# A change to a kernel

A Trainium2 kernel in raw Bass. Each change is traced through the code before it is run; then its result is given, and at the end why.

## The inputs

The reference program's inputs, by name, type and shape:

~~~text
x: float32 [8, 128, 128]
ctx_1024: float32 [8, 128, 128]
mask_Bx1xSxS2_if1: int32 [8, 1, 128, 128]
mask_BxSx1_ff1: float32 [8, 128, 1]
L0_xattn_Wv: float32 [128, 128]
L0_xattn_bv: float32 [128]
L0_xattn_Wk: float32 [128, 128]
L0_xattn_bk: float32 [128]
L0_xattn_Wq: float32 [128, 128]
L0_xattn_bq: float32 [128]
L0_xattn_Wo: float32 [128, 128]
L0_xattn_bo: float32 [128]
L0_xattn_rel_emb: float32 [128, 128]
L0_ffn_clip_x: float32 [1]
L0_ffn_clip_down: float32 [1]
L0_ffn_w_gate: float32 [352, 128]
L0_ffn_w_up: float32 [352, 128]
L0_ffn_w_down: float32 [128, 352]
L1_xattn_wq_w: float32 [128, 128]
L1_xattn_wq_b: float32 [128]
L1_xattn_wk_w: float32 [128, 128]
L1_xattn_wk_b: float32 [128]
L1_xattn_wv_w: float32 [128, 128]
L1_xattn_wv_b: float32 [128]
L1_xattn_wo_w: float32 [128, 128]
L1_xattn_wo_b: float32 [128]
L1_ffn_wqkv: float32 [2, 128, 1536]
L1_ffn_q_scale: float32 [2, 64]
L1_ffn_k_scale: float32 [2, 64]
L1_ffn_wo: float32 [2, 512, 128]
L1_ffn_ln_g: float32 [2, 128]
L1_ffn_ln_b: float32 [2, 128]
L1_ffn_w1: float32 [2, 128, 682]
L1_ffn_b1: float32 [2, 682]
L1_ffn_w2: float32 [2, 341, 128]
L1_ffn_b2: float32 [2, 128]
~~~

## The kernel

This version passes the check below. Parts that the changes do not touch are left out, as marked.

~~~python
from contextlib import ExitStack
import numpy as np
import concourse.bass as bass
from concourse import mybir
F32 = mybir.dt.float32
BF16 = mybir.dt.bfloat16
I32 = mybir.dt.int32
ALU = mybir.AluOpType
ACT = mybir.ActivationFunctionType
AX = mybir.AxisListType
P = 128
NB = 8
T = NB * P
H, D = 16, 8
G, HG = 2, 8
LH, LD = 8, 64
# ... lines 17 to 30 left out
C_IDENT, C_SHIFT, C_BAND, C_ROWMASK, C_ROT, C_END = 0, 128, 256, 384, 392, 392 + 256
A_WQ, A_WK, A_WV, A_WO, A_BV, A_BO, A_BQK, A_REL, A_AM, A_END = 0, 256, 512, 640, 768, 896, 1024, 1028, 1028 + 512, 1548
# ... lines 33 to 48 left out
def constants():
# ... lines 50 to 59 left out
    base = ((half + np.float32(0.4 * LD)) / np.float32(1.4 * LD)).astype(np.float32)
# ... lines 61 to 63 left out
    sign = np.concatenate([-np.ones(32), np.ones(32)]).astype(np.float32)
# ... lines 65 to 67 left out
def build(nc, x_d, ctxT_d, maskT_d, const_d, l0_d, ffn0_d, l1_d, f_d, out_d):
    with ExitStack() as stack:
        def sb(name, shape, dt=F32):
            return stack.enter_context(nc.sbuf_tensor(name, [P, *shape], dt))
        sems = {}
        def sem(name):
            if name not in sems:
                sems[name] = stack.enter_context(nc.semaphore(name))
            return sems[name]
# ... lines 77 to 85 left out
        ident = const[:, C_IDENT:C_IDENT + P]
# ... lines 87 to 90 left out
        st3 = sb("st3", [3, G, T], BF16)
        stU, stW, stX = (st3[:, k, :, :] for k in range(3))
        rel3 = sb("rel3", [3, G, 256], BF16)
# ... lines 94 to 100 left out
        full = sb("full", [2 * G, T])
# ... lines 102 to 116 left out
        rstd = sb("rstd", [NB])
        w_x1 = rest[:, 0:B_END]
        V1 = st3[:, :, :, :].rearrange("p k g t -> p (k g t)").bitcast(F32)[:, 0:NB * H * (D + 1)]\
# ... lines 120 to 126 stand in the diff
        wdT = sb("wdT", [3, P], BF16)
        wsc = sb("wsc", [7])
        winv = sb("winv", [7])
# ... lines 130 to 140 left out
        lneg = sb("lneg", [2, LH])
        tabs = sb("tabs", [2, 2, 2, LD])
        ss = sb("ss", [2 * LH])
        lss = sb("lss", [2 * LH])
# ... lines 145 to 150 stand in the diff
            names = "abcd"[:len(shape)]
            v = base[:, at:at + size]
            return v if len(shape) == 1 else v.rearrange(f"p ({' '.join(names)}) -> p {' '.join(names)}",
                                                         **dict(zip(names, shape)))
        Z = view(zv[:, :], 0, NB, P)
        VP0 = zv[:, :]
        ps = stack.enter_context(nc.psum_tensor("ps", [P, 8, 512], F32))
# ... lines 158 to 160 left out
        HID0 = view(big, 0, 3, T)
        hq = view(big, 3072, 1536).bitcast(BF16).rearrange("p (a b) -> p a b", a=3)
        xq = view(big, 4608, 512).bitcast(BF16)
        silu = view(big, 5120, 2, 512)
        S1 = view(big, 0, 2, T)
        P1 = view(big, 2048, 2, T)
        HG_ = view(big, 4096, 3, T)
        gelu = view(big, 7168, 4, 256)
        blkf = blk[:, :, :, :, :].rearrange("p a b c d -> p (a b c d)").bitcast(F32)
        OA = full[:, 3, :].rearrange("p (j c) -> p j c", j=2)
        OU = full[:, 3, 0:512].rearrange("p (j c) -> p j c", j=2)
        PA = (view(blkf, 4096, HG, NB, P), view(big, 0, HG, NB, P))
        VPAD = view(blkf, 0, D + 1 + 2 * NB * H * (D + 1))
        kblk = view(blkf, 4096, HG, NB, P)
        R = view(blkf, 0, 2, T)
        SQ = view(blkf, 4096, T)
# ... lines 177 to 184 stand in the diff
        @block.sync
        def _(sp):
            sp.dma_start(X[:, :, :], x_d).then_inc(sem("x_in"), 16)
# ... lines 188 to 201 left out
        def _(pe):
            mm, tr = nc.tensor.matmul, nc.tensor.transpose
            def add(out, l, r, start=False):
                return mm(out, l, r, start=start, stop=False, skip_group_check=True)
            def transpose_norm(k):
                for n in range(NB):
                    pe.wait_ge(sem("y"), NB * k + n + 1)
                    i = tr(ps[:, 6 + n // 4, (n % 4) * P:(n % 4 + 1) * P], Y[:, n, :], ident)
                    if n % 4 == 3:
                        i.then_inc(sem("yT_ps"), 1)
            def project(wx, w, src, g, which):
                for c in range(2):
                    i = mm(ps[:, 2 * which + c, :], wx[:, w + P * g:w + P * (g + 1)],
                           src[:, 512 * c:512 * (c + 1)], start=True, stop=True)
                i.then_inc(sem("proj_ps"), 1)
            def second_keys(c):
                i = mm(ps[:, c, :], w_x1[:, B_WK:B_WK + P], ctxT[:, 512 * c:512 * (c + 1)], start=True, stop=True)
                if c == 1:
                    i.then_inc(sem("proj_ps"), 1)
            def values(a):
                for n in range(NB):
                    i = mm(ps[:, (6, 0)[a] + n // 4, (n % 4) * P:(n % 4 + 1) * P], ctxT[:, P * n:P * (n + 1)],
                           (w_x[:, A_WV:A_WV + P], w_x1[:, B_WV:B_WV + P])[a], start=(n % 4 == 0), stop=True, skip_group_check=True)
                i.then_inc(sem("v_ps"), 1)
            def turn_first_o(h):
                pe.wait_ge(sem("o_norm"), 3 + h)
                pe.wait_ge(sem("proj"), 5)
                for n in range(4 * h, 4 * h + 4):
                    i = tr(ps[:, h, (n % 4) * P:(n % 4 + 1) * P], O[:, n, :], ident)
                i.then_inc(sem("oT_ps"), 1)
            def project_first_o(h):
                pe.wait_ge(sem("oT"), 1 + h)
                for n in range(4 * h, 4 * h + 4):
                    i = mm(ps[:, 2 + h, (n % 4) * P:(n % 4 + 1) * P], OT[:, n, :], w_x[:, A_WO:A_WO + P],
                           start=(n % 4 == 0), stop=True, skip_group_check=True)
                i.then_inc(sem("wo_ps"), 1)
            def turn_second_o(h):
# ... lines 239 to 241 left out
                for n in range(4 * h, 4 * h + 4):
                    i = tr(ps[:, 7, (n % 4) * P:(n % 4 + 1) * P], O[:, n, :], ident)
# ... lines 244 to 336 left out
            pe.wait_ge(sem("expd"), G * NCH - 2)
# ... lines 338 to 356 left out
            mm(ps[:, 5, 192:192 + P], wsc[:, 6:7].to_broadcast([P, P]), ident, start=True, stop=True).then_inc(sem("wqT_ps"), 1)
# ... lines 358 to 364 left out
            def spread_max(k):
                pe.wait_ge(sem("pmax"), k + 1)
                mm(ps[:, 5, 0:P], pmax[:, k:k + 1].to_broadcast([P, P]), ident, start=True, stop=True).then_inc(sem("spread"), 1)
# ... lines 368 to 402 left out
            def scores1(n, c):
# ... lines 404 to 415 left out
                i.then_inc(sem("scores1"), 1)
            def turn1(u):
# ... lines 418 to 420 left out
                for c in range(2):
                    if u >= 1:
                        pe.wait_ge(sem("pt1"), 2 * (u - 1) + c + 1)
                    for j in range(4):
                        i = tr(ps[:, 4 + c, P * j:P * (j + 1)], S1[:, u % 2, P * (4 * c + j):P * (4 * c + j + 1)], ident)
                    i.then_inc(sem("turned1"), 1)
            def weigh1(u):
# ... lines 428 to 430 left out
                for h in range(HG):
# ... lines 432 to 435 left out
                    i = mm(ps[r:r + 2 * (D + 1), 6, P * c:P * (c + 1)], VPAD[:, at:at + 2 * (D + 1)],
                           P1[:, u % 2, P * h:P * (h + 1)],
                           start=(c == 0 and g == 0), stop=True, skip_group_check=True)
                i.then_inc(sem("weighed1"), 1)
            def turn_back(n):
# ... lines 441 to 447 left out
                for k in range(G):
                    i = tr(ps[:, 7, P * k:P * (k + 1)], OU[:, n % 2, P * k:P * (k + 1)], ident)
                i.then_inc(sem("o_back"), 1)
            def turn_first_z():
                pe.wait_ge(sem("o_norm"), 9)
                for n in range(4):
                    pe.wait_ge(sem("z_in"), n + 1)
                    i = tr(ps[:, 7, n * P:(n + 1) * P], Z[:, n, :], ident)
                i.then_inc(sem("zT_ps"), 1)
            def turn_second_z():
                pe.wait_ge(sem("lexp"), 2)
                for n in range(4, NB):
                    pe.wait_ge(sem("z_in"), n + 1)
                    i = tr(ps[:, 4, (n % 4) * P:(n % 4 + 1) * P], Z[:, n, :], ident)
                i.then_inc(sem("zT_ps"), 1)
            def turn_next_z(i, q):
                j = q % 4
                pe.wait_ge(sem("z_down"), q + 1)
                pe.wait_ge(sem("lexp"), 2 * i + 2)
                for n in range(2):
                    t = tr(ps[:, 4, P * n:P * (n + 1)], Z[:, 2 * j + n, :], ident)
                t.then_inc(sem("zT_ps"), 1)
            hidden_done = [0]
            def qkv(i, lo=0, hi=3):
                l, n = divmod(i, NB)
                pe.wait_ge(sem("zT"), n // 4 + 1 if l == 0 else 3 + n // 2)
                if i == 0:
                    pe.wait_ge(sem("less_max"), G * NB - 1 if hi == 2 else G * NB)
                else:
                    pe.wait_ge(sem("qkv_read"), i)
                    pe.wait_ge(sem("rotated"), i)
                if hidden_done[0]:
                    pe.wait_ge(sem("ghid"), 3 * hidden_done[0])
                for c in range(lo, hi):
                    m = mm(ps[:, c, :], hT[:, n, :], w_f[:, l, F_QKV + 512 * c:F_QKV + 512 * (c + 1)], start=True, stop=True)
                    if c >= 1:
                        m.then_inc(sem("qk_ps") if c == 1 else sem("v_tile_ps"), 1)
            def turn_qk(i):
                pe.wait_ge(sem("rope"), i + 1)
# ... lines 487 to 493 stand in the diff
                    for j in range(4):
                        t = tr(ps[:, 5 + c, P * j:P * (j + 1)], R[:, i % 2, P * (4 * c + j):P * (4 * c + j + 1)], ident)
                t.then_inc(sem("qkT_ps"), 1)
            def score(i):
                pe.wait_ge(sem("kT"), i + 1)
                if i >= 1:
                    pe.wait_ge(sem("lexp"), 2 * i)
                for c in range(2):
                    add(ps[:, 3 + c, :], ident_b[:, :],
                        band_b[:, :].rearrange("p (o k) -> p o k", o=1).to_broadcast([P, 4, P]), start=True)
                for h in range(LH):
# ... lines 505 to 521 stand in the diff
                m.then_inc(sem("lwo_ps"), 1)
            def turn_p(i):
# ... lines 524 to 541 stand in the diff
                pe.wait_ge(sem("z"), 2 * q + 2)
                pe.wait_ge(sem("lexp"), 2 * min(i + 1, 2 * NB))
                if i >= 2 * NB:
                    pe.wait_ge(sem("yT"), 6 + q)
                mm(ps[:, 3, 0:P].rearrange("p (n e) -> p n e", n=2), const[:, C_SHIFT:C_SHIFT + P],
                   Z[:, 2 * j:2 * j + 2, 64:128], start=True, stop=True).then_inc(sem("shift_ps"), 1)
            def turn_norm(i, q):
                j = q % 4
                pe.wait_ge(sem("lexp"), 2 * min(i + 1, 2 * NB))
                for n in range(2):
                    pe.wait_ge(sem("y"), 3 * NB + 2 * q + n + 1)
                    t = tr(ps[:, 3, P * n:P * (n + 1)], Y[:, 2 * j + n, :], ident)
                t.then_inc(sem("yT_ps"), 1)
            def hidden_third(q, t, first):
                l, j = divmod(q, 4)
                r = FT1[t]
                for m in range(2):
                    x = mm(ps[0:r, first + t, 256 * m:256 * (m + 1)],
                           w_f[:, l, F_W1 + HID * m + P * t:F_W1 + HID * m + P * t + r],
                           YT[:, 256 * j:256 * (j + 1)], start=(m == 0), stop=True, skip_group_check=True)
                x.then_inc(sem("w1_ps"), 1)
            def hidden_wait(i, q):
                pe.wait_ge(sem("yT"), 7 + q)
                pe.wait_ge(sem("rotated"), min(i + 3, 2 * NB))
# ... lines 566 to 569 left out
            def hidden(i, q):
                hidden_wait(i, q)
                for t in range(3):
                    hidden_third(q, t, 0)
            def last_hidden():
                pe.wait_ge(sem("yT"), 14)
                pe.wait_ge(sem("lo_norm"), 2 * NB)
                for t in range(3):
                    hidden_third(7, t, 4)
            def last_down():
                pe.wait_ge(sem("result"), 3)
                for t, r in enumerate(FT1):
                    pe.wait_ge(sem("ghid"), 22 + t)
                    for n in range(2):
                        m = mm(ps[:, 7, P * n:P * (n + 1)], HG_[0:r, t, P * (6 + n):P * (7 + n)],
                               w_f[0:r, 1, F_W2 + P * t:F_W2 + P * (t + 1)], start=(n == 0 and t == 0), stop=(t == 2),
                               skip_group_check=True)
                m.then_inc(sem("w2_ps"), 1)
            def down(i, q):
# ... lines 589 to 593 left out
                for n in range(2):
                    for t, r in enumerate(FT1):
                        m = mm(ps[:, 7, P * n:P * (n + 1)], HG_[0:r, t, P * (2 * j + n):P * (2 * j + n + 1)],
                               w_f[0:r, l, F_W2 + P * t:F_W2 + P * (t + 1)], start=(n == 0 and t == 0), stop=(t == 2),
                               skip_group_check=True)
# ... lines 599 to 602 left out
            scores1(0, 0)
            scores1(0, 1)
            queries1(1)
            for n in range(NB):
                if n + 1 < NB:
                    scores1(n + 1, 0)
# ... lines 609 to 620 left out
                if n + 1 < NB:
                    scores1(n + 1, 1)
# ... lines 623 to 641 left out
            for i in range(2 * NB):
# ... lines 643 to 654 left out
                if i >= 1:
                    if i >= 5 and i % 2 == 1:
                        q = (i - 5) // 2
# ... lines 658 to 664 stand in the diff
                if i == 0:
                    project_second_o(1)
                if i + 1 < 2 * NB:
# ... lines 668 to 670 left out
                        pe.wait_ge(sem("yT"), 7 + (i - 4) // 2)
                    if i == 1:
                        pe.wait_ge(sem("zT"), 2)
# ... lines 674 to 687 stand in the diff
            shift_tokens(17, 7)
            hidden_third(6, 1, 0)
            hidden_third(6, 2, 0)
# ... lines 691 to 696 left out
        def _(dve):
            v = nc.vector
            done = [0]
            def step(i):
                i.then_inc(sem("dve_steps"), 1)
                done[0] += 1
            def settle():
                dve.wait_ge(sem("dve_steps"), done[0])
# ... lines 705 to 707 left out
            def moments(k, src, lo, hi):
                for n in range(lo, hi):
                    step(v.bn_stats(stats[:, n, :], src[:, n, :]))
                settle()
                for n in range(lo, hi):
                    step(v.bn_aggr(mv[:, n, :], stats[:, n, :]))
                settle()
                v.tensor_scalar(ve[:, lo:hi], mv[:, lo:hi, 1], EPS, None, ALU.add).then_inc(sem("ln_var"), 1)
            def normalise(k, src, dst, name, lo, hi):
# ... lines 717 to 719 left out
                for n in range(lo, hi):
                    v.tensor_scalar(dst[:, n, :], src[:, n, :], mv[:, n, 0:1], rstd[:, n:n + 1],
                                    ALU.subtract, ALU.mult).then_inc(sem(name), 1)
            def newton(x, r, tmp, out):
                step(v.tensor_tensor(tmp[:, 0, :], r, r, ALU.mult))
                settle()
                step(v.scalar_tensor_tensor(tmp[:, 1, :], tmp[:, 0, :], -0.5, x, ALU.mult, ALU.mult))
                settle()
                step(v.scalar_tensor_tensor(out, tmp[:, 1, :], 1.5, r, ALU.add, ALU.mult))
                settle()
# ... lines 730 to 750 left out
            def set_ring(c):
# ... lines 752 to 755 left out
                v.tensor_tensor(ring[:, c % RING, :, :, :, 0:heads].rearrange("p b n q h -> p (b n) q h"),
                                src.to_broadcast([P, 2 * NB, QC, heads]),
                                keep[:, :, :, 0:heads].to_broadcast([P, 2 * NB, QC, heads]),
                                ALU.mult).then_inc(sem("ring"), 1)
            def take_values(a):
                dve.wait_ge(sem("v_ps"), a + 1)
                for c in range(2):
                    rows = VP0[:, D + 1:].rearrange("p (n h d) -> p n h d", n=NB, h=H)
                    i = v.tensor_tensor((rows, V1)[a][:, 4 * c:4 * c + 4, :, 0:D],
                                        ps[:, (6, 0)[a] + c, :].rearrange("p (n h d) -> p n h d", n=4, h=H),
                                        (w_x[:, A_BV:A_BV + P], w_x1[:, B_BV:B_BV + P])[a].rearrange("p (o h d) -> p o h d", o=1, h=H)
                                        .to_broadcast([P, 4, H, D]), ALU.add)
# ... lines 768 to 770 left out
            def divide(g, c):
# ... lines 772 to 776 left out
                step(v.reciprocal(halves, o[:, :, :, D]))
                settle()
                step(v.tensor_tensor(r, r, w_x[:, A_AM + 4 * c:A_AM + 4 * c + 4].rearrange("p (n o) -> p n o", o=1)
                                     .to_broadcast([P, 4, HG]), ALU.mult))
                settle()
                for k in range(2):
                    out = O[:, 4 * c:4 * c + 4, 64 * g:64 * (g + 1)].rearrange("p n (j k d) -> p n j k d", k=2, d=D)
                    i = v.tensor_tensor(out[:, :, :, k, :], o[:, :, k, 0:D].rearrange("p (n j) d -> p n j d", n=4),
                                        halves[:, :, k:k + 1].rearrange("p (n j) o -> p n j o", n=4).to_broadcast([P, 4, 4, D]),
                                        ALU.mult)
# ... lines 787 to 789 left out
            def add_projection(a, c):
# ... lines 791 to 793 left out
                v.tensor_tensor(x, ps[:, (2 + c, 7)[a], :].rearrange("p (n e) -> p n e", n=4), x, ALU.add)\
                    .then_inc(sem("res_added"), 1)
                dve.wait_ge(sem("res_added"), 4 * a + c + 1)
            def quantise(src, inv, tmp, out, name=None):
                step(v.tensor_scalar(tmp, src, inv, MAGIC, ALU.mult, ALU.add))
                settle()
                step(v.tensor_scalar(tmp, tmp, MAGIC - QMAX - 1.0, MAGIC + QMAX, ALU.max, ALU.min))
                settle()
                i = v.tensor_scalar(out, tmp, MAGIC, None, ALU.subtract)
                i.then_inc(sem(name), 1) if name else step(i)
            def quantise_raw(src, inv, tmp, name):
                step(v.tensor_scalar(tmp, src, inv, MAGIC, ALU.mult, ALU.add))
                settle()
                v.tensor_scalar(tmp, tmp, MAGIC - QMAX - 1.0, MAGIC + QMAX, ALU.max, ALU.min).then_inc(sem(name), 1)
            def key_block(h):
                if h == 0:
                    dve.wait_ge(sem("proj"), 5)
                i = v.tensor_scalar(kblk[:, h, :, :], full[:, 0, :].rearrange("p (n t) -> p n t", n=NB),
                                    const[:, C_ROWMASK + h:C_ROWMASK + h + 1], None, ALU.mult)
# ... lines 813 to 816 left out
            def quantise_weight(k):
# ... lines 818 to 825 left out
                settle()
                step(v.tensor_scalar(sc, sc, 1.0 / QMAX, None, ALU.mult))
                settle()
# ... lines 829 to 835 stand in the diff
            dve.wait_ge(sem("x_in"), 16)
            norm(0, X, Y, "y")
            dve.wait_ge(sem("const_in"), 16)
            step(v.tensor_copy(ident_b[:, :], ident))
            step(v.tensor_scalar(negid_b[:, :], ident, -1.0, None, ALU.mult))
# ... lines 841 to 847 left out
            settle()
            step(v.tensor_copy(flat(relW), rest[:, 0:512]))
            settle()
            v.tensor_tensor(flat(relX[64:128]), rest[64:128, 0:512], flat(relW[64:128]), ALU.subtract).then_inc(sem("st_set"), 1)
            dve.wait_ge(sem("mask_in"), 16)
            v.tensor_scalar(pen_b[:, :, :].rearrange("p n q -> p (n q)"), maskT, 0, MASKED,
                            ALU.is_equal, ALU.mult).then_inc(sem("penalties"), 1)
# ... lines 855 to 857 left out
            step(v.scalar_tensor_tensor(rest[:, :], two(0), w_x[:, A_BQK + 2:A_BQK + 3], stU[:, 0, :], ALU.add, ALU.subtract))
            settle()
            step(v.tensor_copy(stW[:, 0, :], rest[:, :]))
            settle()
# ... lines 862 to 864 left out
            v.scalar_tensor_tensor(rest[:, :], two(2), w_x[:, A_BQK:A_BQK + 1], high_b, ALU.add, ALU.subtract)\
# ... lines 866 to 868 left out
            settle()
            step(v.tensor_tensor(part[0:64, 1, :], rest[0:64, :], part[0:64, 0, :], ALU.subtract))
            settle()
            step(v.tensor_copy(part[0:64, 0, :], high_b[0:64, :]))
            settle()
# ... lines 874 to 878 left out
            for c in range(G * NCH):
# ... lines 880 to 886 left out
                if c + RING - 1 < G * NCH:
                    if c >= 1:
                        dve.wait_ge(sem("scores"), c)
                    if c + RING - 1 == NCH:
                        settle()
# ... lines 892 to 939 left out
            v.tensor_scalar(gusc[:, :], wsc[:, 0:6], asc[:, 0:1], None, ALU.mult).then_inc(sem("gu_scale"), 1)
# ... lines 941 to 943 left out
            for u in range(6):
# ... lines 945 to 947 left out
                v.scalar_tensor_tensor(h, ps[0:r, 2 * (u % 2) + 1, :], gusc[0:r, 3 + t:4 + t], silu[0:r, u % 2, :],
                                       ALU.mult, ALU.mult).then_inc(sem("hid"), 1)
                dve.wait_ge(sem("hid"), u + 1)
                step(v.tensor_reduce(hmax[0:r, u:u + 1], h, AX.X, ALU.max, apply_absolute_value=True))
            settle()
# ... lines 953 to 958 left out
            def add_feed_forward(c):
# ... lines 960 to 962 left out
                step(v.scalar_tensor_tensor(t, ps[:, 6 + c, :].rearrange("p (n e) -> p n e", n=4), asc[:, 1:2],
                                            sdrow[:, :].rearrange("p (o e) -> p o e", o=1).to_broadcast([P, 4, P]),
                                            ALU.mult, ALU.mult))
                settle()
                v.tensor_tensor(x, t, x, ALU.add).then_inc(sem("res_added"), 1)
# ... lines 968 to 974 left out
            def divide_batch(n):
# ... lines 976 to 978 left out
                step(v.reciprocal(r, o[:, :, :, D]))
                settle()
                v.tensor_tensor(O[:, n, :].rearrange("p (k x d) -> p x k d", k=2, d=D), o[:, :, :, 0:D],
                                r.rearrange("p x (k o) -> p x k o", o=1).to_broadcast([P, H // 2, 2, D]),
                                ALU.mult).then_inc(sem("o_norm"), 1)
            for u in range(G * NB):
                s = ps[:, 2 * (u % 2):2 * (u % 2) + 2, :].rearrange("p b (h k) -> p (b h) k", k=P)
                dve.wait_ge(sem("scores1"), u + 1)
                step(v.tensor_reduce(m1[:, u % 2, :], s, AX.X, ALU.max))
                settle()
                if u >= 2:
                    dve.wait_ge(sem("turned1"), 2 * (u - 1))
                v.tensor_tensor(S1[:, u % 2, :].rearrange("p (h k) -> p h k", h=HG), s,
                                m1[:, u % 2, :].rearrange("p (h o) -> p h o", o=1).to_broadcast([P, HG, P]),
# ... lines 993 to 1003 left out
            heads = lambda t: t.rearrange("p (s h j) -> p s h j", s=2, h=LH)
            def rotate(i):
                l = i // NB
                dve.wait_ge(sem("squared"), i + 1)
                u = ps[:, 0:2, :].rearrange("p s (h j) -> p s h j", h=LH)
                tab = tabs[:, l, :, :, :].rearrange("p c s (o j) -> p c s o j", o=1)
                if i == 0:
# ... lines 1011 to 1016 stand in the diff
                                     tab[:, 1, :, :, 0:32].to_broadcast([P, 2, LH, 32]), ALU.mult))
# ... lines 1018 to 1031 stand in the diff
                                ALU.mult).then_inc(sem("rope"), 1)
            def largest(i):
                dve.wait_ge(sem("lscores"), i + 1)
                if i >= 2:
                    dve.wait_ge(sem("lexp"), 2 * (i - 1))
                v.tensor_reduce(lneg[:, i % 2, :], ps[:, 3:5, :].rearrange("p b (h k) -> p (b h) k", k=P),
                                AX.X, ALU.max, negate=True).then_inc(sem("lmax"), 1)
            def add_output(i):
                n = i % NB
                dve.wait_ge(sem("lwo_ps"), i + 1)
# ... lines 1042 to 1057 stand in the diff
                    dve.wait_ge(sem("gelu"), 3 * q + t + 1)
                    v.scalar_tensor_tensor(HG_[0:r, t, 256 * j:256 * (j + 1)], ps[0:r, t + 4 * (q == 7), 0:256],
                                           w_f[0:r, l, F_B1 + t:F_B1 + t + 1], gelu[0:r, (3 * q + t) % 4, :],
                                           ALU.add, ALU.mult).then_inc(sem("ghid"), 1)
            def add_down(q):
# ... lines 1063 to 1066 left out
                v.tensor_tensor(z, ps[:, 7, 0:256].rearrange("p (n e) -> p n e", n=2), z, ALU.add)\
# ... lines 1068 to 1071 left out
            def quarter_rows(q):
                normalise(7 + q, O, Y, "y", 2 * (q % 4), 2 * (q % 4) + 2)
# ... lines 1074 to 1079 left out
            for i in range(2 * NB):
                largest(i)
                if i == 0:
# ... lines 1083 to 1096 stand in the diff
                    rotate(i + 2)
                if i == 0:
                    add_projection(1, 1)
                    moments(6, X, 4, NB)
                if i >= 3 and i % 2 == 1:
                    quarter_moments((i - 3) // 2)
# ... lines 1103 to 1109 stand in the diff
            gate(6)
            gate(7)
            add_down(6)
            add_down(7)
        @block.scalar
        def _(act):
            a = nc.scalar.activation
            done = [0]
            def step(i):
                i.then_inc(sem("act_steps"), 1)
                done[0] += 1
            def settle():
                act.wait_ge(sem("act_steps"), done[0])
            def root(x, tmp, out, name):
                step(a(tmp, x, ACT.Ln))
                settle()
# ... lines 1126 to 1135 left out
            def take_projection(k, w, slot, bank, bias, first=None):
                act.wait_ge(sem("proj_ps"), k + 1)
                src = ps[:, bank:bank + 2, :].rearrange("p b c -> p (b c)")
                if first is not None:
                    step(a(first, src, ACT.Identity, bias=w[:, bias:bias + 1]))
                a(full[:, slot, :], src, ACT.Identity, bias=w[:, bias:bias + 1]).then_inc(sem("proj"), 1)
            def take_norm(k, scale=1.0, bias=0.0):
                for c in range(2):
                    act.wait_ge(sem("yT_ps"), 2 * k + c + 1)
                    a(YT[:, 512 * c:512 * (c + 1)], ps[:, 6 + c, :], ACT.Identity, bias=bias, scale=scale)\
                        .then_inc(sem("yT"), 1)
            def take_output(k, c):
                act.wait_ge(sem("oT_ps"), 2 * k + c + 1)
                a(OT[:, 4 * c:4 * c + 4, :], ps[:, (c, 7)[k], :].rearrange("p (n e) -> p n e", n=4), ACT.Copy)\
# ... lines 1150 to 1155 left out
            a(relX[0:64], relU[0:64], ACT.Copy).then_inc(sem("lower"), 1)
            act.wait_ge(sem("proj_ps"), 1)
            a(stU[:, 0, :], ps[:, 0:2, :].rearrange("p b c -> p (b c)"), ACT.Identity,
              bias=w_x[:, A_BQK + 2:A_BQK + 3]).then_inc(sem("proj"), 1)
            take_norm(0)
            act.wait_ge(sem("proj_ps"), 2)
            a(high_b, ps[:, 2:4, :].rearrange("p b c -> p (b c)"), ACT.Identity,
              bias=w_x[:, A_BQK:A_BQK + 1]).then_inc(sem("proj"), 1)
            act.wait_ge(sem("proj"), 2)
            a(part[64:128, 1, :], high_b[64:128, :], ACT.Copy).then_inc(sem("query_high"), 1)
            a(stX[0:64, 0, :], stU[0:64, 0, :], ACT.Copy).then_inc(sem("lower"), 1)
            take_projection(2, w_x, 1, 4, A_BQK + 3, stU[:, 1, :])
            take_projection(3, w_x, 3, 2, A_BQK + 1)
            def take_outputs(g, c):
                act.wait_ge(sem("o_ps"), 2 * g + c + 1)
                a(OA[:, c, :], ps[:, 6 + c, :], ACT.Copy).then_inc(sem("oa_taken"), 1)
# ... lines 1172 to 1183 left out
            for i in range(G * NCH + 2):
# ... lines 1185 to 1187 left out
                if i < G * NCH:
# ... lines 1189 to 1191 left out
                    a(St_b[:, i % 2, :], ps[:, i % 4, :], ACT.Copy).then_inc(sem("st_copied"), 1)
# ... lines 1193 to 1206 left out
            for m in range(2):
                a(wqT[:, m, :], ps[:, 4, 192 * m:192 * m + I0 // 2].bitcast(BF16), ACT.Copy).then_inc(sem("wqT"), 1)
# ... lines 1209 to 1211 left out
            for t, r in enumerate(FT0):
                a(wdT[0:r, t, :], ps[0:r, 5, 64 * t:64 * (t + 1)].bitcast(BF16), ACT.Copy).then_inc(sem("wqT"), 1)
            norm_root(2)
            a(sdrow[:, :], ps[:, 5, 192:192 + P], ACT.Copy).then_inc(sem("wqT"), 1)
            take_norm(1)
            nc.scalar.preload_act_table(ACT.Silu)
            for c in range(2):
                act.wait_ge(sem("xq_raw"), c + 1)
                a(xq[:, 512 * c:512 * (c + 1)], YT[:, 512 * c:512 * (c + 1)], ACT.Identity, bias=less_magic[:, :])\
# ... lines 1221 to 1229 left out
            for c in range(2):
                for t, r in enumerate(FT0):
                    act.wait_ge(sem("hq_raw"), 3 * c + t + 1)
                    a(hq[0:r, t, 512 * c:512 * (c + 1)], HID0[0:r, t, 512 * c:512 * (c + 1)], ACT.Identity,
                      bias=less_magic[0:r, :]).then_inc(sem("hq"), 1)
            for c in range(2):
                norm_root(3 + c)
                act.wait_ge(sem("yT_ps"), 5 + c)
                a(YT[:, 512 * c:512 * (c + 1)], ps[:, 6 + c, :], ACT.Identity, bias=0.0, scale=1.0).then_inc(sem("yT"), 1)
                act.wait_ge(sem("proj_ps"), 6 + c)
                a(full[:, 2, 512 * c:512 * (c + 1)], ps[:, 4 + c, :], ACT.Identity, bias=w_x1[:, B_BQK:B_BQK + 1])\
                    .then_inc(sem("proj"), 1)
            def take_turned_z(h):
                act.wait_ge(sem("zT_ps"), h + 1)
                z = ps[:, (7, 4)[h], :].rearrange("p (n t) -> p n t", n=4)
                step(a(hT[0:64, 4 * h:4 * h + 4, :], z[0:64], ACT.Copy))
                a(hT[64:128, 4 * h:4 * h + 4, 1:P], z[64:128, :, 0:P - 1], ACT.Copy).then_inc(sem("zT"), 1)
            def take_next_z(q):
# ... lines 1248 to 1250 left out
                step(a(hT[0:64, 2 * j:2 * j + 2, :], z[0:64], ACT.Copy))
                a(hT[64:128, 2 * j:2 * j + 2, 1:P], z[64:128, :, 0:P - 1], ACT.Copy).then_inc(sem("zT"), 1)
# ... lines 1253 to 1257 left out
            def take_v(i):
                act.wait_ge(sem("v_tile_ps"), i + 1)
                if i >= 3:
                    act.wait_ge(sem("lo_ps"), i - 2)
                a(VL[:, i % 3, :, 0:LD], ps[:, 2, :].rearrange("p (h d) -> p h d", h=LH), ACT.Copy)\
                    .then_inc(sem("qkv_read"), 1)
            def head_root(i):
# ... lines 1265 to 1274 stand in the diff
                    act.wait_ge(sem("lscores"), i - 1)
                step(a(QT[:, i % 2, :, :], ps[:, 5, :].rearrange("p (j t) -> p j t", j=4), ACT.Copy))
                a(KT[:, i % 2, :, :], ps[:, 6, :].rearrange("p (j k) -> p j k", j=4), ACT.Copy).then_inc(sem("kT"), 1)
            def exponential(i):
                act.wait_ge(sem("lmax"), i + 1)
                if i >= 2:
                    act.wait_ge(sem("pT_ps"), 2 * (i - 1))
                for c in range(2):
# ... lines 1283 to 1289 stand in the diff
                    act.wait_ge(sem("pT_ps"), 2 * i + c + 1)
                    if i >= 2:
                        act.wait_ge(sem("lo_ps"), i - 1)
                    a(P1[:, i % 2, 512 * c:512 * (c + 1)], ps[:, 5 + c, :], ACT.Copy).then_inc(sem("p_turned"), 1)
            def take_lower_half(q):
                j = q % 4
                act.wait_ge(sem("z"), 2 * q + 2)
                step(a(O[:, 2 * j:2 * j + 2, 0:64], Z[:, 2 * j:2 * j + 2, 0:64], ACT.Copy))
            def take_shifted_half(q):
                j = q % 4
                settle()
                act.wait_ge(sem("shift_ps"), q + 1)
                a(O[:, 2 * j:2 * j + 2, 64:128], ps[:, 3, 0:P].rearrange("p (n e) -> p n e", n=2), ACT.Copy)\
                    .then_inc(sem("halves"), 1)
            def take_quarter_norm(q):
                l, j = divmod(q, 4)
                act.wait_ge(sem("yT_ps"), 7 + q)
                a(YT[:, 256 * j:256 * (j + 1)], ps[:, 3, 0:256], ACT.Identity, bias=w_f[:, l, F_LN + 1:F_LN + 2],
                  scale=w_f[:, l, F_LN:F_LN + 1]).then_inc(sem("yT"), 1)
            def take_gelu(q):
                l = q // 4
                for t, r in enumerate(FT1):
# ... lines 1312 to 1315 left out
                    a(gelu[0:r, u % 4, :], ps[0:r, t + 4 * (q == 7), 256:512], ACT.Gelu,
                      bias=w_f[0:r, l, F_B1 + 3 + t:F_B1 + 4 + t]).then_inc(sem("gelu"), 1)
            def take_batch(n):
# ... lines 1319 to 1321 left out
                a(OU[:, n % 2, :], ps[:, 6, 0:2 * P], ACT.Copy).then_inc(sem("o_taken"), 1)
            U = G * NB
            for u in range(U + 1):
                if u >= 1:
                    w = u - 1
                    for c in range(2):
# ... lines 1328 to 1330 left out
                        a(P1[:, w % 2, 512 * c:512 * (c + 1)], ps[:, 4 + c, :], ACT.Copy).then_inc(sem("pt1"), 1)
# ... lines 1332 to 1336 left out
                if u < U:
                    act.wait_ge(sem("less_max"), u + 1)
                    a(S1[:, u % 2, :], S1[:, u % 2, :], ACT.Exp, scale=SOFT).then_inc(sem("exp1"), 1)
                if u >= 3 and u % 2 == 1:
                    take_batch((u - 3) // 2)
# ... lines 1342 to 1348 stand in the diff
            take_batch(7)
            head_root(0)
            square(1)
            take_v(1)
            take_turned_qk(0)
            head_root(1)
# ... lines 1355 to 1360 stand in the diff
                if i + 2 < 2 * NB:
                    square(i + 2)
# ... lines 1363 to 1367 left out
                    take_turned_z(1)
                if i >= 3 and i % 2 == 1:
# ... lines 1370 to 1377 stand in the diff
                    take_v(i + 2)
                take_turned_p(i)
# ... lines 1380 to 1388 left out
            take_turned_o(2 * NB - 1)
# ... lines 1390 to 1397 left out
        def _(pool):
            g_ = nc.gpsimd
            row = lambda t: t.rearrange("p (o e) -> p o e", o=1).to_broadcast([P, NB, P])
            g_.memset(VP0, 0.0).then_inc(sem("values_zeroed"), 1)
            pool.wait_ge(sem("values_zeroed"), 1)
            g_.memset(VP0[:, D + 1:].rearrange("p (r c) -> p r c", c=2 * (D + 1))[:, :, D:D + 1], 1.0)\
                .then_inc(sem("value_ones"), 1)
            def add_bias(k, bo, y):
                pool.wait_ge(sem("y"), y)
                g_.tensor_tensor(X[:, :, :], X[:, :, :], row(bo), ALU.add).then_inc(sem("bias_added"), 1)
# ... lines 1408 to 1411 left out
            g_.memset(VPAD, 0.0).then_inc(sem("rows_zeroed"), 1)
            pool.wait_ge(sem("rows_zeroed"), 1)
            pool.wait_ge(sem("v"), 2)
            g_.tensor_copy(VPAD[:, D + 1:].rearrange("p (r c) -> p r c", c=2 * (D + 1))[:, :, 0:D + 1],
# ... lines 1416 to 1419 left out
            g_.memset(hT[64:128, :, 0:1], 0.0).then_inc(sem("h_zeroed"), 1)
# ... lines 1421 to 1424 left out
            for l in range(2):
                sc = w_f[:, l, F_SC:F_SC + P].rearrange("p (s j) -> p s j", s=2)
                g_.tensor_tensor(tabs[:, l, 0, :, :], rot[:, 0], sc, ALU.mult).then_inc(sem("pool_steps"), 1)
# ... lines 1428 to 1437 stand in the diff
                i = g_.tensor_tensor(z, z, bias_row(w_f[:, l, F_B2:F_B2 + P]), ALU.add)
                if l == 1:
                    i.then_inc(sem("z_bias1"), 1)
                    pool.wait_ge(sem("z_bias1"), j + 1)
                    i = g_.tensor_tensor(z, z, x, ALU.add)
# ... lines 1443 to 1476 left out
~~~

## The check

Each version is built for the chip and then run in the instruction-level simulator with its race detector on. The run must end, and the outputs must be finite and agree with the reference within bounds. A version can fail by a data race, a semaphore race, a deadlock, NaN or inf, wrong values, a read of memory that it has not written, or a refusal by the build. The simulator fills memory that was never written with NaN and refuses most reads of bytes that still belong to an earlier tile. The race detector takes semaphore waits and drains, with what follows from them, as order. Queue order serves between TensorE's matmuls and transposes, except in the row-tile case below; on another engine it does not order a compute instruction's write after an earlier compute instruction's read, whatever the distance. It also counts as data races, when nothing orders them, two engines on one PSUM bank and 32-partition quadrant, reads included; two matmuls from different row tiles of one tiling mode into one bank and quadrant; and two Pool instructions in which different Q7 cores both read or both write the same 16 partitions, the cores being counted from each operand's start partition. A wait on an engine's compute instruction covers its earlier compute instructions. Most reads of SBUF or PSUM bytes last written under another tensor's name are refused, padding included.

## Change 1, to the kernel above

~~~diff
--- before.py
+++ after.py
@@ -120,7 +120,6 @@
             .rearrange("p (n h d) -> p n h d", n=NB, h=H)
         less_magic = sb("less_magic", [1])
         ymax = sb("ymax", [2])
-        ones = sb("ones", [P])
         wq_i = sb("wq_i", [2, 3, P], BF16)
         wd_i = sb("wd_i", [I0], BF16)
         wqT = sb("wqT", [2, I0], BF16)
@@ -145,6 +144,7 @@
         lr0 = sb("lr0", [2 * LH])
         lnt = sb("lnt", [2, 2 * LH])
         lr = sb("lr", [2 * LH])
+        lsum = sb("lsum", [2, LH])
         lrec = sb("lrec", [LH])
         def view(base, at, *shape):
             size = int(np.prod(shape))
@@ -177,8 +177,7 @@
         T2 = view(blkf, 5120, T)
         QT = view(blkf, 6144, 2, 4, P)
         KT = view(blkf, 7168, 2, 4, P)
-        VL = view(blkf, 9216, 3, LH, LD + 1)
-        LO = view(blkf, 10776, 2, 512)
+        VL = view(blkf, 9216, 3, LH, LD)
         LOT = full[:, 0, 0:512].rearrange("p (a b) -> p a b", a=4)
         hT = full[:, 1, :].rearrange("p (n t) -> p n t", n=NB)
         block = stack.enter_context(nc.Block())
@@ -487,7 +486,7 @@
                 if i == 0:
                     pe.wait_ge(sem("o_taken"), 8)
                 elif i >= 2:
-                    pe.wait_ge(sem("lo_norm"), i - 1)
+                    pe.wait_ge(sem("loT"), i - 1)
                 else:
                     pe.wait_ge(sem("kT"), i)
                 for c in range(2):
@@ -505,17 +504,12 @@
                     d, j = 64 * (h % 2), h // 2
                     m = add(ps[:, 3 + h % 2, P * j:P * (j + 1)], QT[d:d + 64, i % 2, j, :], KT[d:d + 64, i % 2, j, :])
                 m.then_inc(sem("lscores"), 1)
-            def turn_o(i):
-                pe.wait_ge(sem("lo_norm"), i + 1)
+            def project_o(i):
+                pe.wait_ge(sem("loT"), i + 1)
                 if i >= 1:
                     pe.wait_ge(sem("z"), i)
                 else:
                     pe.wait_ge(sem("res_added"), 6)
-                for j in range(4):
-                    t = tr(ps[:, 7, P * j:P * (j + 1)], LO[:, i % 2, P * j:P * (j + 1)], ident)
-                t.then_inc(sem("loT_ps"), 1)
-            def project_o(i):
-                pe.wait_ge(sem("loT"), i + 1)
                 for j in range(4):
                     m = mm(ps[:, 7, 0:P], LOT[:, j, :], w_f[:, i // NB, F_WO + P * j:F_WO + P * (j + 1)],
                            start=(j == 0), stop=(j == 3))
@@ -524,18 +518,18 @@
                 if i + 1 < 2 * NB:
                     pe.wait_ge(sem("kT"), i + 2)
                 for c in range(2):
-                    pe.wait_ge(sem("lexp"), 2 * i + c + 1)
+                    pe.wait_ge(sem("p_norm"), 2 * i + c + 1)
                     for j in range(4):
                         t = tr(ps[:, 5 + c, P * j:P * (j + 1)], S1[:, i % 2, P * (4 * c + j):P * (4 * c + j + 1)], ident)
                     t.then_inc(sem("pT_ps"), 1)
             def weigh(i):
                 pe.wait_ge(sem("qkv_read"), i + 1)
+                pe.wait_ge(sem("p_turned"), 2 * i + 2)
                 for h in range(LH):
-                    if h % 4 == 0:
-                        pe.wait_ge(sem("p_turned"), 2 * i + h // 4 + 1)
-                    s = 2 * (h % 4) + h // 4
-                    m = mm(ps[:, 5 + h // 4, 65 * (h % 4):65 * (h % 4 + 1)], P1[:, i % 2, P * h:P * (h + 1)],
-                           VL[:, i % 3, s, :], start=(h % 4 == 0), stop=True, skip_group_check=True)
+                    j, c = h // 2, h % 2
+                    m = mm(ps[64 * c:64 * (c + 1), 5, P * j:P * (j + 1)], VL[:, i % 3, h, :],
+                           P1[:, i % 2, P * (4 * c + j):P * (4 * c + j + 1)],
+                           start=(j == 0), stop=True, skip_group_check=True)
                 m.then_inc(sem("lo_ps"), 1)
             def shift_tokens(i, q):
                 j = q % 4
@@ -658,7 +652,7 @@
                         pe.wait_ge(sem("z_down") if q < 4 else sem("result"), q + 1 if q < 4 else q - 3)
                         if q < 4:
                             turn_next_z(i, q)
-                    turn_o(i - 1)
+                    project_o(i - 1)
                 if i >= 4 and i % 2 == 0:
                     turn_norm(i, (i - 4) // 2)
                 turn_p(i)
@@ -674,14 +668,11 @@
                     if 5 <= i <= 11 and i % 2 == 1:
                         pe.wait_ge(sem("zT"), 3 + (i - 5) // 2)
                     score(i + 1)
-                if i >= 1:
-                    project_o(i - 1)
                 if i >= 4 and i % 2 == 0:
                     hidden(i, (i - 4) // 2)
                 weigh(i)
             pe.wait_ge(sem("halves"), 7)
             turn_norm(16, 6)
-            turn_o(2 * NB - 1)
             hidden_wait(16, 6)
             hidden_third(6, 0, 0)
             project_o(2 * NB - 1)
@@ -829,7 +820,6 @@
                 step(v.reciprocal(inv, sc))
                 settle()
                 quantise(src, inv, tmp, out, "wq")
-            step(v.memset(ones[:, :], 1.0))
             step(v.memset(less_magic[:, :], -MAGIC))
             step(v.memset(wsc[:, :], 1.0))
             step(v.memset(hmax[:, :], 0.0))
@@ -1011,6 +1001,8 @@
                     dve.wait_ge(sem("tables"), 1)
                 if i >= 2:
                     dve.wait_ge(sem("qkT_ps"), i - 1)
+                if i >= 1:
+                    dve.wait_ge(sem("pair_sum"), i)
                 step(v.tensor_tensor(heads(R[:, i % 2, :]), u, tab[:, 0].to_broadcast([P, 2, LH, LD]), ALU.mult))
                 t2 = heads(T2)
                 step(v.tensor_tensor(t2[:, :, :, 0:32], u[:, :, :, 32:64],
@@ -1018,14 +1010,12 @@
                 v.tensor_tensor(t2[:, :, :, 32:64], u[:, :, :, 0:32],
                                 tab[:, 1, :, :, 32:64].to_broadcast([P, 2, LH, 32]), ALU.mult)\
                     .then_inc(sem("rotated"), 1)
-                settle()
-                dve.wait_ge(sem("rotated"), i + 1)
-                step(v.tensor_tensor(R[:, i % 2, :], R[:, i % 2, :], T2, ALU.add))
                 step(v.tensor_reduce(ss[:, :], SQ.rearrange("p (h j) -> p h j", j=LD), AX.X, ALU.add))
                 settle()
                 v.tensor_scalar(ss[:, :], ss[:, :], 1e-24, None, ALU.max).then_inc(sem("ss"), 1)
             def unit_norm(i):
                 dve.wait_ge(sem("root"), i + 1)
+                dve.wait_ge(sem("pair_sum"), i + 1)
                 newton(ss[:, :], lr0[:, :], lnt, lr[:, :])
                 r = R[:, i % 2, :].rearrange("p (h j) -> p h j", j=LD)
                 v.tensor_tensor(r, r, lr[:, :].rearrange("p (h o) -> p h o", o=1).to_broadcast([P, 2 * LH, LD]),
@@ -1042,16 +1032,14 @@
                 if i >= NB:
                     dve.wait_ge(sem("z_down"), n // 2 + 1)
                 v.tensor_tensor(Z[:, n, :], ps[:, 7, 0:P], Z[:, n, :], ALU.add).then_inc(sem("z"), 1)
-            def divide_output(i):
-                dve.wait_ge(sem("lo_ps"), i + 1)
-                o = ps[:, 5:7, 0:260].rearrange("p b (h d) -> p b h d", h=4)
-                step(v.reciprocal(lrec[:, :].rearrange("p (b h) -> p b h", b=2), o[:, :, :, LD]))
-                settle()
-                if i >= 2:
-                    dve.wait_ge(sem("loT_ps"), i - 1)
-                v.tensor_tensor(LO[:, i % 2, :].rearrange("p (h b d) -> p b h d", b=2, h=4), o[:, :, :, 0:LD],
-                                lrec[:, :].rearrange("p (b h o) -> p b h o", b=2, h=4).to_broadcast([P, 2, 4, LD]),
-                                ALU.mult).then_inc(sem("lo_norm"), 1)
+            def normalise_p(i, c):
+                dve.wait_ge(sem("lexp"), 2 * i + c + 1)
+                r = lrec[:, 4 * c:4 * c + 4]
+                step(v.reciprocal(r, lsum[:, i % 2, 4 * c:4 * c + 4]))
+                settle()
+                p = S1[:, i % 2, 512 * c:512 * (c + 1)].rearrange("p (h k) -> p h k", h=4)
+                v.tensor_tensor(p, p, r.rearrange("p (h o) -> p h o", o=1).to_broadcast([P, 4, P]), ALU.mult)\
+                    .then_inc(sem("p_norm"), 1)
             def gate(q):
                 l, j = divmod(q, 4)
                 for t, r in enumerate(FT1):
@@ -1083,14 +1071,14 @@
                     divide_batch(7)
                 if i >= 5 and i % 2 == 1:
                     gate((i - 5) // 2)
-                if i >= 1:
-                    divide_output(i - 1)
                 if 2 <= i + 1 < 2 * NB:
                     unit_norm(i + 1)
+                if i >= 4 and i % 2 == 0:
+                    quarter_rows((i - 4) // 2)
+                normalise_p(i, 0)
                 if i >= 5 and i % 2 == 1:
                     add_down((i - 5) // 2)
-                if i >= 4 and i % 2 == 0:
-                    quarter_rows((i - 4) // 2)
+                normalise_p(i, 1)
                 if i == 1:
                     normalise(6, X, Z, "z_in", 4, NB)
                 if i + 2 < 2 * NB:
@@ -1103,7 +1091,6 @@
                 if i >= 1:
                     add_output(i - 1)
             quarter_rows(6)
-            divide_output(2 * NB - 1)
             add_output(2 * NB - 1)
             quarter_moments(7)
             quarter_rows(7)
@@ -1265,10 +1252,10 @@
                 act.wait_ge(sem("ss"), i + 1)
                 root(ss[:, :], lss[:, :], lr0[:, :], "root")
             def take_turned_o(i):
-                act.wait_ge(sem("loT_ps"), i + 1)
+                act.wait_ge(sem("lo_ps"), i + 1)
                 if i >= 1:
                     act.wait_ge(sem("lwo_ps"), i)
-                a(LOT, ps[:, 7, :].rearrange("p (j t) -> p j t", j=4), ACT.Copy).then_inc(sem("loT"), 1)
+                a(LOT, ps[:, 5, :].rearrange("p (j t) -> p j t", j=4), ACT.Copy).then_inc(sem("loT"), 1)
             def take_turned_qk(i):
                 act.wait_ge(sem("qkT_ps"), i + 1)
                 if i >= 2:
@@ -1283,7 +1270,7 @@
                     for j in range(4):
                         k = 4 * c + j
                         e = a(S1[:, i % 2, P * k:P * (k + 1)], ps[:, 3 + c, P * j:P * (j + 1)], ACT.Exp,
-                              bias=lneg[:, i % 2, k:k + 1])
+                              bias=lneg[:, i % 2, k:k + 1], accum_out=lsum[:, i % 2, k:k + 1])
                     e.then_inc(sem("lexp"), 1)
             def take_turned_p(i):
                 for c in range(2):
@@ -1342,7 +1329,7 @@
                 if u == 11:
                     take_output(1, 0)
                 if u == 15:
-                    act.wait_ge(sem("local_zeroed"), 1)
+                    act.wait_ge(sem("scores1"), G * NB)
                     square(0)
                 if u == 16:
                     take_v(0)
@@ -1355,6 +1342,8 @@
             for i in range(2 * NB):
                 if i >= 3 and i % 2 == 1:
                     take_lower_half((i - 3) // 2)
+                if i >= 1:
+                    take_turned_o(i - 1)
                 exponential(i)
                 if i == 1:
                     norm_root(6)
@@ -1370,8 +1359,6 @@
                     take_shifted_half((i - 3) // 2)
                 if 5 <= i <= 11 and i % 2 == 1:
                     take_next_z((i - 5) // 2)
-                if i >= 1:
-                    take_turned_o(i - 1)
                 if i >= 4 and i % 2 == 0:
                     take_quarter_norm((i - 4) // 2)
                 if i + 2 < 2 * NB:
@@ -1428,10 +1415,15 @@
                 for k in (0, 32):
                     i = g_.tensor_tensor(tabs[:, l, 1, :, k:k + 32], rot[:, 1, :, k:k + 32], sc[:, :, 32 - k:64 - k], ALU.mult)
                     i.then_inc(sem("tables") if l == 1 and k == 32 else sem("pool_steps"), 1)
-            pool.wait_ge(sem("scores1"), G * NB)
-            g_.memset(VL[:, :, :, LD:LD + 1], 1.0).then_inc(sem("local_zeroed"), 1)
             bias_row = lambda t: t.rearrange("p (o e) -> p o e", o=1).to_broadcast([P, 2, P])
+            def sum_pairs(i):
+                pool.wait_ge(sem("rotated"), i + 1)
+                g_.tensor_tensor(R[:, i % 2, :], R[:, i % 2, :], T2, ALU.add).then_inc(sem("pair_sum"), 1)
+            for i in range(5):
+                sum_pairs(i)
             for q in range(8):
+                for i in range(5 + 2 * q, min(7 + 2 * q, 2 * NB)):
+                    sum_pairs(i)
                 l, j = divmod(q, 4)
                 z, x = Z[:, 2 * j:2 * j + 2, :], X[:, 2 * j:2 * j + 2, :]
                 pool.wait_ge(sem("halves"), q + 1)
~~~

### Trace

1. The hunks, in order.
- `ones` goes; `lsum` [2, LH] comes.
- `VL` loses its 65th column (9216 to 10752 in `blkf`); `LO` goes.
- `turn_qk` waits on `loT` in place of `lo_norm`.
- `turn_o` goes; `project_o` takes its `z`/`res_added` waits.
- `turn_p` waits on `p_norm`; `weigh` writes O transposed into bank 5, by 64-partition halves.
- The PE loop calls `project_o(i - 1)` before `turn_p(i)`; the tail loses `turn_o`.
- `memset(ones)` goes.
- `rotate` waits on `pair_sum` and loses the R+T2 add; `unit_norm` waits on `pair_sum`.
- `divide_output` (`lrec`, `LO`, `lo_norm`) goes; `normalise_p` (`lrec`, `lsum`, S1, `p_norm`) comes. The DVE loop is reordered.
- `take_turned_o` reads bank 5 after `lo_ps`; `exponential` gains `accum_out`; `square(0)` waits on `scores1`; `take_turned_o` moves to the top of the ACT loop.
- Pool drops the ones memset and gains `sum_pairs`.

2. Does the new `weigh` compute the same product? `score` puts head h in bank `3 + h % 2`, block `h // 2`, and exponential block `k = 4*c + j` keeps that, so P1 block 4c+j is head 2j+c. The new code pairs `VL[:, i % 3, h, :]` with block `4 * c + j`, c = h%2, j = h//2. Head 7 gives block 7 and rows 64..127 of column block 3. Row 128j+64c+d = 64h+d is the order that the old `LO` columns had, so `LOT[:, j, :]` meets the same rows of `F_WO`.

3. Do the start flags lose data? h=0 clears bank 5 in quadrants 0 and 1, h=1 in quadrants 2 and 3. The Trainium skill's PSUM page gives the cleared region as bank times written quadrants, so neither touches the other half. Later blocks have disjoint columns with clear bits and overwrite. These are column tiles with one full row span, so the row-tile conflict does not arise.

4. Bank 5 readers. `weigh(i)` waits `p_turned` 2i+2, so ACT has read both halves before it writes. `take_turned_o(i)` waits `lo_ps` i+1. The next writer, `turn_qk`, waits `loT` i-1: for `turn_qk(4)`, three copies, that of tile 2 included. `turn_p(i)` then waits `kT` i+2, after the QT and KT copies. Ordered.

5. Bank 7 and LOT. `project_o(3)` waits `loT` 4 and `z` 3, so `add_output(2)` has read bank 7. `take_turned_o(4)` waits `lwo_ps` 4 before rewriting LOT. Trip 0 keeps `res_added` 6 in `project_o(0)`. These hold.

6. R and T2. `rotate(i)` increments `rotated` on its last T2 write; Pool waits `rotated` i+1, which covers the two earlier DVE writes. `rotate(i+1)` waits `pair_sum` i+1 before rewriting T2, and R's slot also waits `qkT_ps` i-1. `unit_norm(i)` waits `pair_sum` i+1 before reading R. Closed.

7. Is Pool order a cycle? At q=0 Pool runs sums 5 and 6 before `halves` 1. Sum 6 needs `rotate(6)`, in DVE trip 4. The user of Pool's q=0 work, `add_down(0)`, is in trip 5, after `unit_norm(6)`, which needs that same sum anyway. The waits of `quarter_moments` are left out; its source O is written by ACT.

8. `normalise_p` buffers. `lsum` slot i%2 is rewritten after `pT_ps` 2(i-1), which follows `p_norm` 2(i-2)+2 and hence the DVE reads. `lrec[0:4]` was last read by the multiply of `normalise_p(i-1, 0)`; the settle in `normalise_p(i-1, 1)` covers it. `lrec[4:8]`, last read by `normalise_p(i-1, 1)`, is covered by the settle inside `normalise_p(i, 0)`. All of `lsum` is written by `accum_out`, an output ACTIVATE supports, before `lexp`.

9. DVE order. At i=5 `add_down(0)` sits between the two `normalise_p` calls. `normalise_p(5, 0)` needs only `lexp` 11, from ACT with no PE work of trip 5 ahead of it that waits on DVE's later steps. PE waits `z_down` 1 before `project_o(4)` and `turn_p(5)`, and `add_down(0)` precedes `normalise_p(5, 1)`. At i=4 `quarter_rows(0)` precedes `normalise_p(4, 0)`, but PE's `turn_norm` already stood before `turn_p`, so no new edge closes a loop.

10. The removed `local_zeroed` wait. `square(0)` now waits `scores1` 16 itself, which frees `kblk` (4096..12288) for SQ, and for VL in the following `take_v(0)`. `tables` still orders Pool before `rotate(0)`. No 65th column is read any more.

11. The waits that go with `divide_output`: who else used `lo_norm`? It had the only printed increment, one per tile, 16 in all. The waits were in `turn_qk` (replaced), `turn_o` (removed) and one more, in unchanged code: `last_hidden` has `pe.wait_ge(sem("yT"), 14)` and then `pe.wait_ge(sem("lo_norm"), 2 * NB)`. No hunk touches it. Could a left-out line increment `lo_norm`? The old `turn_qk` and `turn_o` counted exactly one per `divide_output`, and none of the added lines increments `lo_norm`, so the count stays 0 against 16.

12. Is `last_hidden` called? The call falls in left-out lines 691 to 696. Yet `gate(7)` reads `ps[0:r, t + 4 * (q == 7), 0:256]`, banks 4 to 6, and only `last_hidden` issues `hidden_third(7, t, 4)`. `last_down` also waits `ghid` 22 to 24, which `gate(7)` supplies. So the passing kernel must call it. PE then stops at the wait; `w1_ps` never reaches the quarter-7 count, `gate(7)` finds no gelu, `add_down(7)` never runs and the output never finishes.

13. Weighing: the main loop, transposed product, Pool sums and in-place normalisation are ordered in the printed lines. The orphaned `lo_norm` wait is certain on every schedule and meets the PE near the end. No earlier certain fault was found; a race in left-out lines remains possible but has no printed support. The forecast is a hang.

Verdict before the run: it deadlocks (chance of passing: 3 in 100).

### Result

The version deadlocked.

~~~text
DeadlockException: Deadlock detected!
simulate(): machine quiescent with 32 timeline(s) still parked — deadlock:
  Core 0: PE is stuck at I-4032 (Matmult, kernel.py:553): lo_norm (Sem184) is 0 and must be >= 16. Nothing found on this core adds to it.
  Core 0: SP is stuck at I-65 (DMACopy, kernel.py:198): result (Sem109) is 2 and must be >= 3. DVE I-5493 (TensorTensor, kernel.py:1055) would add 1, but comes 4 i
~~~

## Trying a fix

Step 11 found it: `last_hidden` still waits `lo_norm` for 2 * NB, hence PE's 0 against 16. SP's `result`, 2 against 3, follows; its line is cut. The orphaned wait must instead cover ACT's last bank 5 read, which `loT` 16 marks.

~~~diff
--- before.py
+++ after.py
@@ -568,5 +568,5 @@
             def last_hidden():
                 pe.wait_ge(sem("yT"), 14)
-                pe.wait_ge(sem("lo_norm"), 2 * NB)
+                pe.wait_ge(sem("loT"), 2 * NB)
                 for t in range(3):
                     hidden_third(7, t, 4)
~~~

`take_turned_o` adds one `loT` per tile, 16 in all, and `project_o(15)` already waits for that value, so no new cycle arises. It orders the write of bank 5 after its last reader; `weigh(15)` had waited for `p_turned` 32, which covers bank 6 and the earlier reads of bank 4. No other printed wait names a removed semaphore. The remaining risk is a race or wrong values that the hang hid, mostly in left-out lines. Chance of passing: 86 in 100.

The patched version passed the check.

The pass confirms that the orphaned wait alone blocked this version and that no further fault shows in the check; a chip run was not made. The patch cures it and gives up nothing of the change. "ACT's last bank 5 read" is false: `take_gelu(7)` reads bank 5 later; `loT` 16 marks the last read before `last_hidden` writes. Deleting the wait looks possible too, as `project_o(15)` already waits for that count; that version was not run.

## Why change 1 failed

The deciding rule comes from the code and the message: a wait needs increments that reach its count. Before the change `divide_output` supplied them, after its reads of banks 5 and 6, so the wait also kept `last_hidden` from overwriting those banks too early.

A chip would hang too (not run): the Trainium skill's page on debugging hangs lists unsatisfiable semaphore waits as a cause.

The trace in hindsight. The forecast was right, and step 11 decided it.

One detail is false: step 5 puts `project_o(0)` in trip 0, but the PE loop calls `project_o(i - 1)` only under `if i >= 1:`, so it runs in trip 1, and its `res_added` 6 wait holds there. Recounted and holding: `kblk` spans 4096 to 12288, `VL` ends at 10752, `gate(7)` feeds `ghid` 22 to 24, and `normalise_p(5, 0)` needs `lexp` 11.

Step 6 gives the `qkT_ps` count i-1 of `rotate(i)` in a sentence about `rotate(i+1)`, which waits for `qkT_ps` i; the order it argues for holds.

Step 12 names only `add_down(7)` as never run; `add_down(6)` also follows `gate(7)` in the DVE tail, which is why `result` stops at 2. The call of `last_hidden` and other increments of `lo_norm` rested on left-out lines, and the message settles both. The Pool order examined in step 7 made no deadlock: the patched version keeps it and passes.

To carry over. When a change deletes the code that increments a semaphore, list every wait on that name, tail helpers in unchanged code included, and check that each still has a source reaching its count.
